# A change to a kernel

A Trainium2 kernel in raw Bass. Each change is traced through the code before it is run; then its result is given, and at the end why.

## The inputs

From the reference program:

~~~python
kernel_name = 'mk_gnn_ffn_d1_gnn_r8_7fe556'
~~~

The reference program's inputs, by name, type and shape:

~~~text
x: float32 [6250, 512]
src: int32 [106250]
dst: int32 [106250]
L0_gnn_W_self: float32 [512, 512]
L0_gnn_b_self: float32 [512]
L0_gnn_W_neigh: float32 [512, 512]
L0_gnn_gamma: float32 [512]
L0_gnn_beta: float32 [512]
L0_gnn_alpha: float32 []
L0_ffn_w_gate: float32 [1408, 512]
L0_ffn_w_up: float32 [1408, 512]
L0_ffn_w_down: float32 [512, 1408]
~~~

## The kernel

This version passes the check below. Parts that the changes do not touch are left out, as marked.

~~~python
from contextlib import ExitStack
import numpy as np
import concourse.bass as bass
from concourse import mybir
ALU = mybir.AluOpType
ACT = mybir.ActivationFunctionType
F32 = mybir.dt.float32
F16 = mybir.dt.float16
I32 = mybir.dt.int32
AX = mybir.AxisListType
RMAX = bass.bass_isa.ReduceOp.max
P = 128
EPS = 1e-5
XSCALE = 1024.0
RSQRT_GUESS = float(0x5F1FFFF9 - (1 << 31))
RSQRT_FIRST, RSQRT_GAIN = 2.38924456, 0.703952253
EXPONENT_BITS = 0x7F800000
TWICE_BIAS_BITS = float(0x7F000000)
STEPS = 18
PER_LOAD = 3
LOADS = STEPS // PER_LOAD
TICKS = 18
BIG = float(1 << 17)
FAR = 20000.0
def after(eng, s, n):
    if n > 0:
        eng.wait_ge(s, n)
def build(nc, x, src, dst, W_self, b_self, W_neigh, gamma, beta, alpha, w_gate, w_up, w_down, out):
    N, D = x.shape
    E = src.shape[0]
    FFN = w_gate.shape[0]
    KT = D // P
    FT = FFN // P
    NG = FT * KT
    BLOCKS = -(-N // P)
    LAST = N - (BLOCKS - 1) * P
    PASS = STEPS * P
    EP = 125
    SEG = 17
    EROW = E // EP
    NSEG = EROW // SEG
    assert EP * NSEG * SEG == E
    GROUP = 7
    GROUPS = BLOCKS // GROUP
    assert GROUP * GROUPS == BLOCKS
    SIZE = [1] + [4] * 12
    FIRST = [sum(SIZE[:c]) for c in range(len(SIZE))]
    CHUNKS = len(SIZE)
    assert sum(SIZE) == BLOCKS
    CHUNK_OF = [c for c in range(CHUNKS) for _ in range(SIZE[c])]
    HELD_X, HELD_Y = 8, KT
    HELD = HELD_X + HELD_Y + FT
    HELD_BLOCKS = [7, 10, 12, 15, 18, 20, 23, 26, 28, 31, 34, 36] + list(range(BLOCKS - FT, BLOCKS))
    assert len(HELD_BLOCKS) == HELD
    NTH_HELD = {b: d for d, b in enumerate(HELD_BLOCKS)}
    LATER = [b for b in range(BLOCKS) if b not in NTH_HELD]
    NTH_LATER = {b: n for n, b in enumerate(LATER)}
    LATER_AT = [3, 6, 9, 12]
    HELD_IN = [5, 5, 5, 4, 4]
    HELD_FIRST = 4
    assert sum(HELD_IN) == HELD and HELD_BLOCKS[0] >= len(HELD_IN) + 2
    HELD_AT = {}
# ... lines 63 to 67 left out
        for n, quarter in enumerate(quarters[ahead:]):
            HELD_AT.setdefault((t, 2 + n * 16 // len(quarters[ahead:])), []).append(quarter)
        d += count
    LANES = 5
    sums_left = [(c, kind, i, w) for c in range(CHUNKS)
                 for kind, n in (("up", FT), ("down", 2)) for i in range(n) for w in range(2)]
    FSTEPS, BEFORE, in_bank, turn = [], {}, [None] * LANES, 0
    while sums_left or any(in_bank):
        turn += 1
        for bank_of in range(LANES):
            if turn < bank_of:
                continue
            held_sums, g = in_bank[bank_of] or (None, 0)
            if held_sums is None or g == (KT if held_sums[1] == "up" else FT):
                in_bank[bank_of] = None
                if not sums_left:
                    continue
                if held_sums:
                    BEFORE[sums_left[0]] = held_sums
                held_sums, g = sums_left.pop(0), 0
            c, kind, i, w = held_sums
            FSTEPS.append((c, kind, i, g, w, bank_of))
            in_bank[bank_of] = (held_sums, g + 1)
    SID = {key[:5]: s for s, key in enumerate(FSTEPS)}
    NSTEPS = len(FSTEPS)
    TAKES = {}
    for s, (c, kind, i, g, w, bank_of) in enumerate(FSTEPS):
        if kind == "down":
            TAKES.setdefault((c, g), s)
    AT = {}
    FEWER, MORE, EVEN = 29.2, 37.2, 35.2
    pos = 5.06
    for s, (c, kind, i, g, w, bank_of) in enumerate(FSTEPS):
        if c and (kind, i, g, w) == ("up", 0, 0, 0):
            pos = max(pos, FIRST[c] + SIZE[c] + 1 + 16.2 / TICKS, 7.1)
        t, k = int(pos), int((pos - int(pos)) * TICKS)
        AT.setdefault((t, k), []).append(s)
        pace = EVEN if t >= BLOCKS - FT else FEWER if t in NTH_LATER else MORE
        pos += 2.05 / 132 if c == 0 else SIZE[c] / 4 / pace
    SLOTS = int(pos) + 1
    for t in range(2, BLOCKS + 2):
        c = CHUNK_OF[t - 2]
# ... lines 110 to 112 left out
    SLOT_OF = {s: t for (t, k), steps in AT.items() for s in steps}
    AGG_AT = [[] for _ in range(TICKS)]
    for j in range(STEPS):
        AGG_AT[2 + j * (TICKS - 2) // STEPS].append(j)
    def is_last(kind, g):
        return g == (KT if kind == "up" else FT) - 1
    BY_VECTOR, NTH = {}, {}
    counts, products = [0, 0], 0
    for s, (c, kind, i, g, w, bank_of) in enumerate(FSTEPS):
# ... lines 122 to 124 left out
            counts[by] += 1
            BY_VECTOR[s], NTH[s] = by, counts[by]
    HIGH_AT = {SID[c, "up", f, KT - 1, 1] + 3: (c, f) for c in range(CHUNKS) for f in range(FT)}
    LOW_AT = {SID[c, "up", f, KT - 1, 1] + 6: (c, f) for c in range(CHUNKS) for f in range(FT)}
    DN_NTH = {key: n + 1 for n, key in enumerate(sorted(
        ((c, i, w) for c in range(CHUNKS) for i in range(2) for w in range(2)),
        key=lambda key: SID[key[0], "down", key[1], FT - 1, key[2]]))}
    assert [SID[c, "up", f, KT - 1, 0] for c in range(CHUNKS) for f in range(FT)] == sorted(
        SID[c, "up", f, KT - 1, 0] for c in range(CHUNKS) for f in range(FT))
    LAST_DOWN = [max(SID[c, "down", i, FT - 1, w] for i in range(2) for w in range(2)) for c in range(CHUNKS)]
    assert len(HIGH_AT) == len(LOW_AT) == CHUNKS * FT and max(LOW_AT) < NSTEPS
    ends = [SID[c, "up", f, KT - 1, 1] for c in range(CHUNKS) for f in range(FT)]
    assert all(b - a > 6 for a, b in zip(ends, ends[2:])), [b - a for a, b in zip(ends, ends[2:])]
    AT_OF = {s: at for at, steps in AT.items() for s in steps}
    for (c, g), s in TAKES.items():
        assert s > SID[c, "up", g, KT - 1, 1] + 6
    for s, (c, f) in HIGH_AT.items():
        assert not c or s >= max(SID[c - 1, "down", i, f, w] for i in range(2) for w in range(2))
    TURN_AT, ADD_AT = {}, {}
    room = [(t, k) for t in range(SLOTS) for k in ((2, 16) if t < BLOCKS + 2 else (2, 6, 10, 14))]
    for c in range(CHUNKS - 1):
        for j in range(SIZE[c]):
# ... lines 147 to 151 left out
    def last_use_of_x1T(c):
        return max(SID[c, "up", i, KT - 1, w] for i in range(FT) for w in range(2)) + 1
    def last_use_of_hT(c, f):
        return max(SID[c, "down", i, f, w] for i in range(2) for w in range(2)) + 1
    RANGES_FROM = 9
    TILE_AT, TURN_TILE_AT = {}, {}
# ... lines 158 to 165 left out
    TILE_BLOCK = {n: at for at, tiles in TILE_AT.items() for n in tiles}
    PIECES = [(0, 0, 16), (0, 16, NG), (1, 0, 24), (1, 24, NG)] + [(2, FT * i, FT * i + FT) for i in range(KT)]
    PIECE_AT = {}
# ... lines 169 to 173 left out
    table = nc.dram_tensor("node_table", (BLOCKS * P, 2 * D), F16, kind="Internal").ap()
    own_rows = nc.dram_tensor("own_rows", ((BLOCKS + 1) * P, D), F32, kind="Internal").ap()
    BIAS = BLOCKS * P
    xnt_rows = nc.dram_tensor("xnt_rows", (BLOCKS * P, D), F32, kind="Internal").ap()
    src_pad = nc.dram_tensor("src_pad", (E + PASS,), I32, kind="Internal").ap()
    dst_pad = nc.dram_tensor("dst_pad", (E + PASS,), F32, kind="Internal").ap()
    with ExitStack() as ctx:
        def sb(name, shape, dt):
            return ctx.enter_context(nc.sbuf_tensor(name, shape, dt))
        def bank(name):
            return ctx.enter_context(nc.psum_tensor(name, [P, 512], F32))
        def sem(name):
            return ctx.enter_context(nc.semaphore(name))
# ... lines 187 to 195 left out
        HSR = 3
# ... lines 197 to 201 left out
        wself = sb("wself", [P, KT, D], F32)
        XJR = 1
        xj = sb("xj", [P, XJR, KT, P], F32)
# ... lines 205 to 246 left out
        osc = sb("osc", [P, 1], F32)
        idx_o = sb("idx_o", [P, STEPS], I32)
        dstv_o = sb("dstv_o", [P, STEPS], F32)
        agg_ps, tr_ps, own_ps = bank("agg_ps"), bank("tr_ps"), bank("own_ps")
        f_ps = [bank(f"f_ps{i}") for i in range(LANES)]
        rows32 = rows[:, :, :].rearrange("p a b -> p (a b)").bitcast(F32).rearrange("p (a b) -> p a b", b=D)
        xgroup = [rows32[:, 0:GROUP], rows32[:, GROUP:2 * GROUP], x1[:, 0:GROUP]]
        XLAST = rows32[:, 2 * GROUP]
# ... lines 255 to 261 left out
        WTR = 3
        wtern = hsxflat[:, 4 * D:7 * D].rearrange("p (n g k) -> p n g k", n=WTR, g=KT)
        work16 = work[:, :, :].rearrange("p a b -> p (a b)").bitcast(F16).rearrange("p (a b) -> p a b", b=2 * D)
        YR = 5
        ystage = [work16[:, i] for i in range(3)] + [hsxflat[:, i * D:(i + 2) * D] for i in (8, 10)]
        XTR = 3
# ... lines 268 to 271 left out
        def xb(i):
            return XLAST if i == BLOCKS - 1 else xgroup[(i // GROUP) % 3][:, i % GROUP]
        def xnT(i):
            return held[NTH_HELD[i]] if i in NTH_HELD else xnT_ring[NTH_LATER[i] % XTR]
# ... lines 276 to 278 left out
        tern32 = tern[:, :, :, :].rearrange("p w g k -> p w (g k)").bitcast(F32)
        hit = [tern32[0:EP, w, 0:BLOCKS * NSEG].rearrange("p (b s) -> p b s", b=BLOCKS) for w in (1, 2)]
        YB = 4
        t_ps, w_ps, y_ps = [agg_ps, tr_ps], [f_ps[4], own_ps], f_ps
        h, t2, neg, x1s = work[:, 0], work[:, 1], work[:, 2], work[:, 3]
        outb = [work[:, 4], work[:, 5]]
        HSDR = 4
        hsd = [acc[:, i // 2, i % 2] for i in range(HSDR)]
        LOADED = [(0, 1), (1, 2), (2, 4), (4, 7)] + [(GROUP * g, GROUP * g + GROUP) for g in range(1, GROUPS)]
        STAT = [(0, 2)] + LOADED[2:]
# ... lines 289 to 306 left out
        ld_xj = [sem(f"ld_xj{i}") for i in range(XJR)]
# ... lines 308 to 311 left out
        v_dl, v_hot, v_degs, v_inv, v_h0, v_chain, v_t2, v_xx, v_x1, v_n1, v_lo1, v_hsd, v_own = (
            sem(n) for n in ("v_dl", "v_hot", "v_degs", "v_inv", "v_h0", "v_chain", "v_t2", "v_xx", "v_x1", "v_n1", "v_lo1", "v_hsd",
                             "v_own"))
        p_used, p_deg, p_t1, p_sd, p_own, p_ff, p_t4 = (
            sem(n) for n in ("p_used", "p_deg", "p_t1", "p_sd", "p_own", "p_ff", "p_t4"))
# ... lines 317 to 320 left out
            sem(n) for n in ("o_ld", "o_hot", "o_rows", "o_used", "o_agg", "o_hs", "o_sum", "o_st", "o_dl", "o_inv"))
        sp_turn, pool_turn = sem("sp_turn"), sem("pool_turn")
        def out_bank(b):
            return own_ps if b >= FIRST[-1] and (b - FIRST[-1]) % 2 else tr_ps
        EARLY = len(HELD_IN)
        def sums(b):
            return f_ps[0] if b < EARLY and b % 2 else agg_ps
        def held_bank(d):
            return f_ps[(2 + d) % 4] if d < HELD_FIRST else f_ps[2 + d % 2]
        def ups(c, f):
            return c * FT + f
        block_ctx = ctx.enter_context(nc.Block())
        @block_ctx.sync
        def _(sp):
            def load_x(g):
                lo, hi = LOADED[g]
                hi = min(hi, BLOCKS - 1)
                buf = xgroup[(lo // GROUP) % 3][:, lo % GROUP:lo % GROUP + hi - lo]
                if lo >= 3 * GROUP:
                    sp.wait_ge(a_xn, lo - 2 * GROUP)
                sp.dma_start(buf, x[lo * P:hi * P, :].rearrange("(t p) d -> p t d", p=P)).then_inc(ld_x[g], 16)
            by_tile = [w.rearrange("(i p) (g k) -> p i g k", p=P, k=P) for w in (w_gate, w_up, w_down)]
            def load_piece(q):
                w, lo, hi = PIECES[q]
                if w:
                    sp.wait_ge(v_cmp, (w - 1) * FT + (hi - 1) // KT + 1)
                groups = KT if w < 2 else FT
                sp.dma_start(wstage[:, lo:hi].rearrange("p (i g) k -> p i g k", g=groups),
                             by_tile[w][:, lo // groups:hi // groups]).then_inc(ld_w[q], 16)
# ... lines 350 to 356 left out
            def load_edges(b):
                if b >= 2:
                    sp.wait_ge(gathered[LOADS - 1], (b - 1) * 16 * PER_LOAD)
                    sp.wait_ge(v_dl, b - 1)
                at = sp.value_load(rangei[0:1, b:b + 1], min_val=0, max_val=E)
                sp.dma_start(idx[:, b % 2, :], src_pad[bass.ds(at, PASS)].rearrange("(p e) -> p e", p=P)).then_inc(
                    ld_idx[b % 2], 16)
                sp.dma_start(dstv[:, b % 2, :], dst_pad[bass.ds(at, PASS)].rearrange("(p e) -> p e", p=P)).then_inc(
                    ld_dv[b % 2], 16)
            def load_once(i):
# ... lines 367 to 386 left out
                if i == 8:
                    sp.dma_start(wself[:, :, :], W_self.rearrange("(k p) n -> p k n", p=P)).then_inc(ld_self, 16)
                if i == BLOCKS - 5:
                    sp.wait_ge(ld_pads, 64)
# ... lines 391 to 393 left out
            def store_table(i):
                sp.wait_ge(a_yhi, i + 1)
                sp.wait_ge(v_ylo, i + 1)
                sp.dma_start(table[i * P:(i + 1) * P, :], ystage[i % YR]).then_inc(st_y[i % YR], 16)
            def store_turned(i):
                n = NTH_LATER[i]
                sp.wait_ge(a_xnT, i + 1)
                sp.dma_start(xnt_rows[i * P:(i + 1) * P, :], xnT(i).rearrange("p k n -> p (k n)")).then_inc(st_xt[n % XTR], 16)
# ... lines 402 to 415 left out
            for i in range(XTR):
                sp.wait_ge(st_xt[i], 16 * len(range(i, len(LATER), XTR)))
            sp.wait_ge(st_bias, 16)
            sp.wait_ge(p_tern, 3 * FT)
# ... lines 420 to 449 left out
            def begun(b):
                at = sp.value_load(rangei[0:1, 3 * BLOCKS + 1 + b:3 * BLOCKS + 2 + b], min_val=0, max_val=BIAS)
                return own_rows[bass.ds(at, P), :]
            def load_own(b):
                if b >= HSR:
                    sp.wait_ge(v_x1, b - HSR + 1)
                n = LAST if b == BLOCKS - 1 else P
                sp.dma_start(hsx[:, b % HSR, 0:D], own_rows[b * P:(b + 1) * P, :] if b in NTH_HELD else begun(b)).then_inc(
                    ld_own[b % HSR], 16)
                sp.dma_start(hsx[0:n, b % HSR, D:], x[b * P:b * P + n, :]).then_inc(ld_own[b % HSR], 16)
            def load_turned(b):
                n = NTH_LATER[b]
                after(sp, p_own, n - XJR + 1)
                sp.dma_start(xj[:, n % XJR].rearrange("p k n -> p (k n)"), xnt_rows[b * P:(b + 1) * P, :]).then_inc(
                    ld_xj[n % XJR], 16)
            def load_held(d):
                after(sp, st_hsd[d % HSDR], 16 * (d // HSDR))
                sp.dma_start(hsd[d % HSDR], begun(HELD_BLOCKS[d])).then_inc(ld_hsd[d % HSDR], 16)
            def store_held(d):
                sp.wait_ge(v_hsd, d + 1)
                b = HELD_BLOCKS[d]
                sp.dma_start(own_rows[b * P:(b + 1) * P, :], hsd[d % HSDR]).then_inc(st_hsd[d % HSDR], 16)
            def next_held(d):
                store_held(d)
                if d >= 1 and d + HSDR - 1 < HELD:
                    load_held(d + HSDR - 1)
            def store_out(b):
                sp.wait_ge(v_out, b + 1)
                n = LAST if b == BLOCKS - 1 else P
                sp.dma_start(out[b * P:b * P + n, :], outb[b % 2][0:n]).then_inc(st_out[b % 2], 16)
# ... lines 480 to 485 left out
            for t in range(SLOTS):
# ... lines 487 to 489 left out
                if t == len(HELD_IN):
                    for i in range(HSDR):
                        sp.wait_ge(st_hsd[i], 16 * len(range(i, HELD, HSDR)))
                for k in range(TICKS):
                    for d, quarter in HELD_AT.get((t, k), ()):
                        if quarter == KT - 1:
                            next_held(d)
                    if k == 3 and t + 2 < BLOCKS:
                        load_edges(t + 2)
                    if k == 13 and t + 1 in NTH_LATER:
                        load_turned(t + 1)
                    if k == 14 and t + 2 < BLOCKS:
                        load_own(t + 2)
                    if (t, k) in ADD_AT:
                        store_out(ADD_AT[t, k])
            for b in range(FIRST[-1], BLOCKS):
                store_out(b)
            for i in range(2):
                sp.wait_ge(st_out[i], 16 * len(range(i, BLOCKS, 2)))
        @block_ctx.gpsimd
        def _(pool):
# ... lines 511 to 529 left out
            def tern_tile(n):
                pool.wait_ge(v_cmp, n + 1)
                after(pool, p_tern, n - WTR + 1)
                pool.tensor_tensor(wtern[:, n % WTR], wcmp[:, n % 2, 0], wcmp[:, n % 2, 1], ALU.subtract).then_inc(pool_tern, 1)
# ... lines 534 to 544 left out
            for i in range(YR):
                pool.wait_ge(st_y[i], 16 * len(range(i, BLOCKS, YR)))
            def gather_load(of, load, s):
                for j in range(load * PER_LOAD, (load + 1) * PER_LOAD):
                    pool.indirect_dma_start(
                        out=rows[:, j, :], out_offset=None, in_=table[:, :],
                        in_offset=bass.IndirectOffsetOnAxis(ap=of[:, j:j + 1], axis=0)).then_inc(s, 16)
            def overflow():
                passes = pool.alloc_register("pool_passes")
# ... lines 554 to 578 left out
        def _(pe):
            pe.sem_inc(o_used, 1)
            pe.wait_ge(pool_c, 4)
            def turn0(i):
                pe.wait_ge(a_xn, i + 1)
                after(pe, a_xnT, i - 1)
                for k in range(KT):
                    mm = pe.transpose(t_ps[i % 2][:, k * P:(k + 1) * P], xn[i % 3][:, k * P:(k + 1) * P], identf[:, :])
                mm.then_inc(p_t0, 1)
            def product(to, turned_rows, weight, k):
                return pe.matmul(to[:, :], turned_rows[:, k, :], weight[:, k, :], start=(k == 0), stop=(k == KT - 1),
                                 skip_group_check=True)
            def turn_weights(n):
                pe.wait_ge(pool_tern, n + 1)
                after(pe, a_tern, n - 1)
                for g in range(KT):
                    mm = pe.matmul(w_ps[n % 2][:, g * P:(g + 1) * P], wtern[:, n % WTR, g, :], ident[:, :],
                                   start=True, stop=True)
                mm.then_inc(p_tern, 1)
# ... lines 598 to 648 left out
            def degree(b):
                pe.wait_ge(v_degs, 3 * (b + 1))
                after(pe, v_lo1, b - 2)
                after(pe, v_out, turned_back[0])
                pe.matmul(tr_ps[:, 0:1], degs[:, :], ones[:, 0:1], start=True, stop=True).then_inc(p_deg, 1)
            def sum_step(b, j):
                agg = sums(b)
                if j == 0:
                    pe.wait_ge(v_hot, b + 1)
                    after(pe, v_h0, b - 1 if b < EARLY else b)
                    if b == 1:
                        pe.wait_ge(v_hsd, HELD_FIRST)
                if j % PER_LOAD == 0:
                    pe.wait_ge(gathered[j // PER_LOAD], (b + 1) * 16 * PER_LOAD)
                pe.matmul(agg[:, :], hot[:, b % 2, :, j], rows[:, j, 0:D], start=(j == 0), stop=False,
                          skip_group_check=True)
                mm = pe.matmul(agg[:, :], hot[:, b % 2, :, j], rows[:, j, D:2 * D], start=False, stop=(j == STEPS - 1),
                               skip_group_check=True)
                if j % PER_LOAD == PER_LOAD - 1:
                    mm.then_inc(p_used, 1)
            def held_part(d, k):
                if k == 0:
                    after(pe, v_hsd, d - 1)
                mm = product(held_bank(d), held[d], wself, k)
                if k == KT - 1:
                    mm.then_inc(p_sd, 1)
            def own_part(b, k):
                n = NTH_LATER[b]
                if k == 0:
                    after(pe, v_own, n)
                    pe.wait_ge(ld_xj[n % XJR], 16 * (n // XJR + 1))
                mm = product(own_ps, xj[:, n % XJR], wself, k)
                if k == KT - 1:
                    mm.then_inc(p_own, 1)
            def turn_x1(b):
                pe.wait_ge(a_x1s, b + 1)
                after(pe, v_lo1, b)
                after(pe, v_out, turned_back[0])
                pe.wait_ge(v_inv, min(b + 3, BLOCKS))
                for k in range(KT):
                    mm = pe.transpose(tr_ps[:, k * P:(k + 1) * P], x1s[:, k * P:(k + 1) * P], identf[:, :])
                mm.then_inc(p_t1, 1)
            turned_back = [0]
            def turn_out(b, at):
                c = CHUNK_OF[b]
                t = b - FIRST[c]
                pe.wait_ge(a_dn, KT * (c + 1))
                after(pe, v_out, b if c < CHUNKS - 1 or t == 0 else b - 1)
                pe.wait_ge(v_lo1, min(at[0] - 2 + (at[1] > 11), BLOCKS))
                pe.wait_ge(v_inv, min(at[0] + (at[1] > 6), BLOCKS))
                turned_back[0] = b + 1
                for k in range(KT):
                    mm = pe.transpose(out_bank(b)[:, k * P:(k + 1) * P], yT[:, k, t * P:(t + 1) * P], identf[:, :])
                mm.then_inc(p_t4, 1)
            def step(s):
                c, kind, i, g, w, bank_of = FSTEPS[s]
                width = SIZE[c] * P
                to = f_ps[bank_of][:, 0:width]
                up = kind == "up"
                if g:
                    before = SID[c, kind, i, g - 1, w]
                    if BY_VECTOR[before]:
                        pe.wait_ge(v_scaled, NTH[before])
                    else:
                        pe.wait_ge(a_scaled, NTH[before])
                elif (c, kind, i, w) not in BEFORE:
                    pe.wait_ge(v_hsd, HELD)
                    pe.wait_ge(v_h0, EARLY)
                else:
                    pc, pkind, pi, pw = BEFORE[c, kind, i, w]
                    if pkind == "down":
                        pe.wait_ge(a_dn, DN_NTH[pc, pi, pw])
                    elif pw == 0:
                        pe.wait_ge(a_silu, ups(pc, pi) + 1)
                    else:
                        pe.wait_ge(v_h, ups(pc, pi) + 1)
                if up:
                    if g == 0 and w == 0 and i == 0:
                        last = FIRST[c] + SIZE[c]
                        pe.wait_ge(v_lo1, last)
# ... lines 729 to 736 left out
                pe.matmul(to, lhs, parts[0], start=g == 0, stop=False, skip_group_check=True)
                pe.matmul(to, lhs, parts[1], start=False, stop=True, skip_group_check=True).then_inc(p_ff, 1)
            pe.wait_ge(a_yhi, BLOCKS)
            pe.wait_ge(v_ylo, BLOCKS)
            pe.wait_ge(v_scl, 1)
            pe.wait_ge(ld_self, 16)
            for t in range(SLOTS):
# ... lines 744 to 747 left out
                for k in range(TICKS):
# ... lines 749 to 756 left out
                            sum_step(t, j)
                    if k == 11 and 0 <= t - 2 < BLOCKS:
                        turn_x1(t - 2)
                    if t in NTH_LATER and k in LATER_AT:
                        own_part(t, LATER_AT.index(k))
                    for d, part in HELD_AT.get((t, k), ()):
                        held_part(d, part)
# ... lines 764 to 766 left out
        def _(act):
            def stat_group(i):
                return next(g for g, (lo, hi) in enumerate(STAT) if i < hi)
            def normalised(i):
                act.wait_ge(v_stat, stat_group(i) + 1)
                after(act, p_t0, i - 2)
                act.activation(xn[i % 3], xb(i), ACT.Identity, bias=nmr[:, i:i + 1], scale=rstd[:, i:i + 1]).then_inc(a_xn, 1)
            def turned(i):
                act.wait_ge(p_t0, i + 1)
                if i in NTH_LATER:
                    n = NTH_LATER[i]
                    if n >= XTR:
                        act.wait_ge(p_y, LATER[n - XTR] + 1)
                        act.wait_ge(st_xt[n % XTR], 16 * (n // XTR))
                elif NTH_HELD[i] >= HELD_X + HELD_Y:
                    act.wait_ge(v_cmp, 2 * FT + NTH_HELD[i] - HELD_X - HELD_Y + 1)
                act.activation(xnT(i).rearrange("p k n -> p (k n)"), t_ps[i % 2][:, :], ACT.Copy).then_inc(a_xnT, 1)
            def y_high(i):
                act.wait_ge(p_y, i + 1)
                after(act, st_y[i % YR], 16 * (i // YR))
                if i == 0:
                    act.wait_ge(v_osc, 1)
                act.activation(ystage[i % YR][:, 0:D], y_ps[i % YB][:, :], ACT.Copy, scale=osc[:, 0:1]).then_inc(a_yhi, 1)
            def keep_weights(n):
                w, i = divmod(n, FT)
                act.wait_ge(p_tern, n + 1)
                if n == FT:
                    act.wait_ge(v_rng, 1)
                act.activation(tern[:, w, i * KT:(i + 1) * KT, :].rearrange("p g k -> p (g k)"), w_ps[n % 2][:, :],
                               ACT.Copy).then_inc(a_tern, 1)
# ... lines 797 to 808 left out
            def step(s):
# ... lines 810 to 814 left out
                if not is_last(kind, g):
                    if not BY_VECTOR[s]:
                        act.wait_ge(p_ff, s + 1)
                        act.activation(ps, ps, ACT.Copy, scale=ratio[:, w if up else 2, j:j + 1]).then_inc(a_scaled, 1)
                elif up and w == 0:
                    u = ups(c, i)
                    act.wait_ge(p_ff, s + 1)
                    after(act, v_h, u - 1)
                    if u == 0:
                        for n in range(HSDR):
                            act.wait_ge(st_hsd[n], 16 * len(range(n, HELD, HSDR)))
                    act.activation(acc[:, 0, u % 2, 0:width], ps, ACT.Silu, scale=scl[:, 0, j:j + 1]).then_inc(a_silu, 1)
                elif not up:
                    act.wait_ge(p_ff, s + 1)
                    after(act, p_t4, FIRST[c])
                    act.activation(yT[:, 2 * i + w, 0:width], ps, ACT.Copy, scale=scl[:, 2, j:j + 1]).then_inc(a_dn, 1)
                if s in HIGH_AT:
# ... lines 832 to 834 left out
                    if hc:
                        act.wait_ge(p_ff, last_use_of_hT(hc - 1, f))
                    else:
                        act.wait_ge(p_sd, HELD)
                    act.activation(hT[:, 0, f, 0:width], acc[:, 1, u % 2, 0:width], ACT.Copy).then_inc(a_hi, 1)
            def residual(b):
                act.wait_ge(ld_own[b % HSR], 32 * (b // HSR + 1))
                act.activation(hsx[:, b % HSR, D:], hsx[:, b % HSR, D:], ACT.Identity, bias=nmr[:, b:b + 1],
                               scale=rstd1[:, b:b + 1]).then_inc(a_xx, 1)
            def slope(b):
                act.wait_ge(v_t2, b + 1)
                after(act, v_xx, b)
                act.activation(neg, t2, ACT.Relu, scale=-1.0).then_inc(a_neg, 1)
            def norm_x1(b):
                act.wait_ge(v_n1, b + 1)
                after(act, p_t1, b)
                act.activation(x1s, x1[:, b % X1R], ACT.Identity, bias=nmn[:, 0:1], scale=rsn[:, 1:2]).then_inc(a_x1s, 1)
            def high_x1(b):
                c = CHUNK_OF[b]
                act.wait_ge(p_t1, b + 1)
                if c >= 2:
                    act.wait_ge(p_ff, last_use_of_x1T(c - 2))
                elif b == 0:
                    act.wait_ge(p_sd, HELD_X)
                n = (b - FIRST[c]) * P
                act.activation(x1T[:, c % 2, 0, :, n:n + P], tr_ps[:, :].rearrange("p (k n) -> p k n", k=KT), ACT.Copy,
                               scale=XSCALE).then_inc(a_hi1, 1)
# ... lines 862 to 874 left out
        def _(dve):
            dve.sem_inc(o_sum, 1)
            linked = [0]
            def link(ins):
                ins.then_inc(v_pro, 1)
                linked[0] += 1
                dve.wait_ge(v_pro, linked[0])
            def block_stats(b):
                src_ = xb(b)
                link(dve.bn_stats(st6p[:, :], src_))
                link(dve.bn_aggr(mv[:, b, :], st6p[:, :]))
# ... lines 886 to 901 left out
            def largest_weight():
                dve.wait_ge(ld_neigh, 16)
                dve.tensor_reduce(wmax[:, 0:1], wneigh.rearrange("p k d -> p (k d)"), AX.X, ALU.max,
                                  apply_absolute_value=True).then_inc(v_wmax, 1)
            def table_scale():
                dve.wait_ge(pool_w, 1)
                link(dve.tensor_scalar(fsc[:, 0, :], wmaxa[:, :], 1e-30, None, ALU.max))
                link(dve.reciprocal(fsc[:, 1, :], fsc[:, 0, :]))
                link(dve.tensor_scalar(fsc[:, 2, :].bitcast(I32), fsc[:, 1, :].bitcast(I32), EXPONENT_BITS, None, ALU.bitwise_and))
                link(dve.tensor_scalar(osc[:, :], fsc[:, 2, :], 2.0 ** 6, None, ALU.mult))
                dve.sem_inc(v_osc, 1)
            def y_low(i):
                dve.wait_ge(a_yhi, i + 1)
                dve.scalar_tensor_tensor(out=ystage[i % YR][:, D:2 * D], in0=y_ps[i % YB][:, :], scalar=osc[:, 0:1],
                                         in1=ystage[i % YR][:, 0:D], op0=ALU.mult, op1=ALU.subtract).then_inc(v_ylo, 1)
            def over_blocks(v):
                return v[0:EP, None, :].broadcast_to((EP, BLOCKS, NSEG))
            def over_segs(v):
                return v[0:EP, :, None].broadcast_to((EP, BLOCKS, NSEG))
            def edge_ranges(i):
# ... lines 922 to 945 left out
                if i == RANGES_FROM + 7:
                    dve.tensor_reduce(ranges[0:EP, BLOCKS:2 * BLOCKS], hit[1], AX.X, ALU.max).then_inc(v_rng, 1)
                if i == RANGES_FROM + 15:
                    dve.wait_ge(pool_rng, 1)
# ... lines 950 to 978 left out
            def largest_scales():
                dve.tensor_reduce(fmax[:, 0:1], scl[:, 0, :], AX.X, ALU.max)
                dve.tensor_reduce(fmax[:, 1:2], scl[:, 1, :], AX.X, ALU.max).then_inc(v_fmax, 1)
# ... lines 982 to 994 left out
            def one_hot(b):
                dve.wait_ge(ld_dv[b % 2], 16 * (b // 2 + 1))
                after(dve, v_hot, b)
                dve.tensor_scalar(dstl[:, :], dstv[:, b % 2, :], base_m[:, b:b + 1], None, ALU.subtract).then_inc(v_dl, 1)
                dve.wait_ge(v_dl, b + 1)
                after(dve, p_used, (b - 1) * LOADS)
                dve.tensor_tensor(hot[:, b % 2, :, :], dstl[:, None, :].broadcast_to((P, P, STEPS)), node_j[:, :, :],
                                  ALU.is_equal).then_inc(v_hot, 1)
            def count_edges(b):
                dve.wait_ge(v_hot, b + 1)
                after(dve, p_deg, b)
                for lo, hi in ((0, 44), (44, 88), (88, P)):
                    with nc.allow_low_precision(reason="whole numbers up to STEPS"):
                        dve.tensor_reduce(degs[:, lo:hi], hot[:, b % 2, lo:hi, :], AX.X, ALU.add).then_inc(v_degs, 1)
                    yield
            for b in range(2):
# ... lines 1011 to 1054 left out
            def overflow():
# ... lines 1056 to 1059 left out
                with dve.If(any_ > 0):
                    with dve.Fori(0, BLOCKS) as b:
                        beyond = dve.value_load(rangei[0:1, bass.ds(b + 2 * BLOCKS, 1)], min_val=0, max_val=E)
                        with dve.If(beyond > 0):
# ... lines 1064 to 1074 left out
                            dve.wait_ge(o_agg, m + 1)
                            dve.tensor_scalar(inv[:, 0:1], own_ps[:, 0:1], 1.0, osc[:, 0:1], ALU.max, ALU.mult).then_inc(o_inv, 1)
                            dve.wait_ge(o_inv, m * 2 + 1)
                            dve.reciprocal(inv[:, 1:2], inv[:, 0:1]).then_inc(o_inv, 1)
                            dve.wait_ge(o_inv, m * 2 + 2)
                            dve.wait_ge(o_hs, m * 16 + 16)
                            dve.scalar_tensor_tensor(out=hsx[:, 0, 0:D], in0=agg_ps[:, :], scalar=inv[:, 1:2], in1=hsx[:, 0, 0:D],
                                                     op0=ALU.mult, op1=ALU.add).then_inc(o_sum, 1)
                            dve.reg_add(blocks_, blocks_, 1)
            chained = [0]
            def chain(ins):
                ins.then_inc(v_chain, 1)
                chained[0] += 1
            def chain_done():
                after(dve, v_chain, chained[0])
            def degree_ratio(b):
                dve.wait_ge(p_deg, b + 1)
                after(dve, v_h0, b - 1)
                chain_done()
                chain(dve.tensor_scalar(inv[:, 2:3], tr_ps[:, 0:1], 1.0, osc[:, 0:1], ALU.max, ALU.mult))
                chain_done()
                dve.reciprocal(inv[:, b % 2:b % 2 + 1], inv[:, 2:3]).then_inc(v_inv, 1)
            def held_own(d):
                dve.wait_ge(p_sd, d + 1)
                dve.wait_ge(ld_hsd[d % HSDR], 16 * (d // HSDR + 1))
                dve.tensor_tensor(hsd[d % HSDR], held_bank(d)[:, :], hsd[d % HSDR], ALU.add).then_inc(v_hsd, 1)
            def add_own(b):
                dve.wait_ge(p_own, NTH_LATER[b] + 1)
                dve.wait_ge(ld_own[b % HSR], 32 * (b // HSR + 1))
                own_ = hsx[:, b % HSR, 0:D]
                dve.tensor_tensor(own_, own_ps[:, :], own_, ALU.add).then_inc(v_own, 1)
            def add_out(b):
                dve.wait_ge(p_t4, b + 1)
                after(dve, st_out[b % 2], 16 * (b // 2))
                dve.tensor_tensor(outb[b % 2], out_bank(b)[:, :], x1[:, b % X1R], ALU.add).then_inc(v_out, 1)
            def step(s):
                c, kind, i, g, w, bank_of = FSTEPS[s]
# ... lines 1112 to 1115 left out
                if not is_last(kind, g):
                    if BY_VECTOR[s]:
                        dve.wait_ge(p_ff, s + 1)
                        dve.tensor_scalar(ps, ps, ratio[:, w if up else 2, j:j + 1], None, ALU.mult).then_inc(v_scaled, 1)
                elif up and w == 1:
                    u = ups(c, i)
                    dve.wait_ge(p_ff, s + 1)
                    dve.wait_ge(a_silu, u + 1)
                    after(dve, a_hi, u - 1)
                    after(dve, v_hlo, u - 1)
                    dve.scalar_tensor_tensor(out=acc[:, 1, u % 2, 0:width], in0=ps, scalar=scl[:, 1, j:j + 1],
                                             in1=acc[:, 0, u % 2, 0:width], op0=ALU.mult, op1=ALU.mult).then_inc(v_h, 1)
                if s in LOW_AT:
                    lc, f = LOW_AT[s]
                    u, width = ups(lc, f), SIZE[lc] * P
                    dve.wait_ge(a_hi, u + 1)
                    dve.tensor_tensor(hT[:, 1, f, 0:width], acc[:, 1, u % 2, 0:width], hT[:, 0, f, 0:width],
                                      ALU.subtract).then_inc(v_hlo, 1)
            def low_x1(b):
                c = CHUNK_OF[b]
                n = (b - FIRST[c]) * P
                dve.wait_ge(a_hi1, b + 1)
                dve.scalar_tensor_tensor(out=x1T[:, c % 2, 1, :, n:n + P], in0=tr_ps[:, :].rearrange("p (k n) -> p k n", k=KT),
                                         scalar=XSCALE, in1=x1T[:, c % 2, 0, :, n:n + P], op0=ALU.mult,
                                         op1=ALU.subtract).then_inc(v_lo1, 1)
            def norms(t):
# ... lines 1142 to 1145 left out
                if first:
                    dve.wait_ge(p_used, LOADS * (b + 1))
                    dve.wait_ge(v_inv, b + 1)
                    if b in NTH_LATER:
                        dve.wait_ge(v_own, NTH_LATER[b] + 1)
                    else:
                        dve.wait_ge(ld_own[b % HSR], 32 * (b // HSR + 1))
                    after(dve, v_t2, b)
                    dve.scalar_tensor_tensor(out=h, in0=agg[:, :], scalar=inv[:, b % 2:b % 2 + 1], in1=own_[:, 0:D], op0=ALU.mult,
                                             op1=ALU.add).then_inc(v_h0, 1)
                    yield
                    dve.wait_ge(v_h0, b + 1)
# ... lines 1158 to 1194 left out
                if first:
# ... lines 1196 to 1200 left out
                    dve.scalar_tensor_tensor(out=t2, in0=h, scalar=rsn[:, 0:1], in1=beta_b[:, :], op0=ALU.mult,
                                             op1=ALU.add).then_inc(v_t2, 1)
                    yield
                if t + 1 < BLOCKS:
# ... lines 1205 to 1208 left out
                if first:
                    dve.wait_ge(a_neg, b + 1)
                    dve.wait_ge(a_xx, b + 1)
                    dve.scalar_tensor_tensor(out=own_[:, D:], in0=neg, scalar=neg_alpha[:, 0:1], in1=own_[:, D:], op0=ALU.mult,
                                             op1=ALU.add).then_inc(v_xx, 1)
                    yield
                    dve.wait_ge(v_xx, b + 1)
                    after(dve, v_out, b - X1R + 1)
                    dve.scalar_tensor_tensor(out=x1[:, b % X1R], in0=t2, scalar=0.0, in1=own_[:, D:], op0=ALU.max,
                                             op1=ALU.add).then_inc(v_x1, 1)
                    yield
                if first:
# ... lines 1221 to 1227 left out
            for t in range(SLOTS):
# ... lines 1229 to 1232 left out
                for k in range(TICKS):
# ... lines 1234 to 1239 left out
                    next(part, None)
                    if k == 9 and 0 < t < BLOCKS:
                        degree_ratio(t)
                    if k == 16 and t in NTH_LATER:
                        add_own(t)
                    for d, quarter in HELD_AT.get((t, k), ()):
                        if quarter == KT - 1:
# ... lines 1247 to 1251 left out
_INS = ["x", "src", "dst", "L0_gnn_W_self", "L0_gnn_b_self", "L0_gnn_W_neigh", "L0_gnn_gamma", "L0_gnn_beta",
        "L0_gnn_alpha", "L0_ffn_w_gate", "L0_ffn_w_up", "L0_ffn_w_down"]
def kernel(**inputs):
# ... lines 1255 to 1258 left out
    for name in _INS:
# ... lines 1260 to 1263 left out
        args.append(nc.dram_tensor(f"in_{name}", a.shape, mybir.dt.from_np(a.dtype), kind="ExternalInput").ap())
    shape = np.shape(inputs["x"])
    args.append(nc.dram_tensor("out_nodes", shape, F32, kind="ExternalOutput").ap())
# ... lines 1267 to 1270 left out
~~~

## The check

Each version is built for the chip and then run in the instruction-level simulator with its race detector on. The run must end, and the outputs must be finite and agree with the reference within bounds. A version can fail by a data race, a semaphore race, a deadlock, NaN or inf, wrong values, a read of memory that it has not written, or a refusal by the build. The simulator fills memory that was never written with NaN and refuses most reads of bytes that still belong to an earlier tile.

## Change 1, to the kernel above

~~~diff
--- before.py
+++ after.py
@@ -68,42 +68,49 @@
         for n, quarter in enumerate(quarters[ahead:]):
             HELD_AT.setdefault((t, 2 + n * 16 // len(quarters[ahead:])), []).append(quarter)
         d += count
-    LANES = 5
+    LANES = 6
+    FROM_LANES = 5
+    GROUPS_OF = {"up": KT, "down": FT, "own": KT}
     sums_left = [(c, kind, i, w) for c in range(CHUNKS)
                  for kind, n in (("up", FT), ("down", 2)) for i in range(n) for w in range(2)]
+    own_left = [b for b in LATER if b >= FROM_LANES]
     FSTEPS, BEFORE, in_bank, turn = [], {}, [None] * LANES, 0
+    AT = {}
+    PACE, EVEN = 38.0, 35.0
+    pos = 5.06
     while sums_left or any(in_bank):
         turn += 1
         for bank_of in range(LANES):
             if turn < bank_of:
                 continue
             held_sums, g = in_bank[bank_of] or (None, 0)
-            if held_sums is None or g == (KT if held_sums[1] == "up" else FT):
+            if held_sums is None or g == GROUPS_OF[held_sums[1]]:
                 in_bank[bank_of] = None
-                if not sums_left:
+                if own_left and own_left[0] - 0.75 <= pos:
+                    b = own_left.pop(0)
+                    job = (CHUNK_OF[b], "own", b, 0)
+                elif sums_left:
+                    job = sums_left.pop(0)
+                else:
                     continue
                 if held_sums:
-                    BEFORE[sums_left[0]] = held_sums
-                held_sums, g = sums_left.pop(0), 0
+                    BEFORE[job] = held_sums
+                held_sums, g = job, 0
             c, kind, i, w = held_sums
+            if c and (kind, i, g, w) == ("up", 0, 0, 0):
+                pos = max(pos, FIRST[c] + SIZE[c] + 1 + 16.2 / TICKS, 7.1)
+            t, k = int(pos), int((pos - int(pos)) * TICKS)
+            AT.setdefault((t, k), []).append(len(FSTEPS))
             FSTEPS.append((c, kind, i, g, w, bank_of))
             in_bank[bank_of] = (held_sums, g + 1)
+            pos += (2 if kind == "own" else SIZE[c] / 4) / (PACE if t < BLOCKS - FT else EVEN)
+    assert not own_left
     SID = {key[:5]: s for s, key in enumerate(FSTEPS)}
     NSTEPS = len(FSTEPS)
     TAKES = {}
     for s, (c, kind, i, g, w, bank_of) in enumerate(FSTEPS):
         if kind == "down":
             TAKES.setdefault((c, g), s)
-    AT = {}
-    FEWER, MORE, EVEN = 29.2, 37.2, 35.2
-    pos = 5.06
-    for s, (c, kind, i, g, w, bank_of) in enumerate(FSTEPS):
-        if c and (kind, i, g, w) == ("up", 0, 0, 0):
-            pos = max(pos, FIRST[c] + SIZE[c] + 1 + 16.2 / TICKS, 7.1)
-        t, k = int(pos), int((pos - int(pos)) * TICKS)
-        AT.setdefault((t, k), []).append(s)
-        pace = EVEN if t >= BLOCKS - FT else FEWER if t in NTH_LATER else MORE
-        pos += 2.05 / 132 if c == 0 else SIZE[c] / 4 / pace
     SLOTS = int(pos) + 1
     for t in range(2, BLOCKS + 2):
         c = CHUNK_OF[t - 2]
@@ -115,7 +122,7 @@
     for j in range(STEPS):
         AGG_AT[2 + j * (TICKS - 2) // STEPS].append(j)
     def is_last(kind, g):
-        return g == (KT if kind == "up" else FT) - 1
+        return g == FT - 1 if kind == "down" else g == KT - 1 or kind == "own"
     BY_VECTOR, NTH = {}, {}
     counts, products = [0, 0], 0
     for s, (c, kind, i, g, w, bank_of) in enumerate(FSTEPS):
@@ -125,7 +132,8 @@
             counts[by] += 1
             BY_VECTOR[s], NTH[s] = by, counts[by]
     HIGH_AT = {SID[c, "up", f, KT - 1, 1] + 3: (c, f) for c in range(CHUNKS) for f in range(FT)}
-    LOW_AT = {SID[c, "up", f, KT - 1, 1] + 6: (c, f) for c in range(CHUNKS) for f in range(FT)}
+    ends = [SID[c, "up", f, KT - 1, 1] for c in range(CHUNKS) for f in range(FT)]
+    LOW_AT = {a + min(6, b - a - 1): divmod(u, FT) for u, (a, b) in enumerate(zip(ends, ends[2:] + [NSTEPS + 6] * 2))}
     DN_NTH = {key: n + 1 for n, key in enumerate(sorted(
         ((c, i, w) for c in range(CHUNKS) for i in range(2) for w in range(2)),
         key=lambda key: SID[key[0], "down", key[1], FT - 1, key[2]]))}
@@ -133,13 +141,14 @@
         SID[c, "up", f, KT - 1, 0] for c in range(CHUNKS) for f in range(FT))
     LAST_DOWN = [max(SID[c, "down", i, FT - 1, w] for i in range(2) for w in range(2)) for c in range(CHUNKS)]
     assert len(HIGH_AT) == len(LOW_AT) == CHUNKS * FT and max(LOW_AT) < NSTEPS
-    ends = [SID[c, "up", f, KT - 1, 1] for c in range(CHUNKS) for f in range(FT)]
-    assert all(b - a > 6 for a, b in zip(ends, ends[2:])), [b - a for a, b in zip(ends, ends[2:])]
+    assert all(b - a > 4 for a, b in zip(ends, ends[2:]))
     AT_OF = {s: at for at, steps in AT.items() for s in steps}
     for (c, g), s in TAKES.items():
-        assert s > SID[c, "up", g, KT - 1, 1] + 6
+        assert s > max(low for low, of in LOW_AT.items() if of == (c, g))
     for s, (c, f) in HIGH_AT.items():
         assert not c or s >= max(SID[c - 1, "down", i, f, w] for i in range(2) for w in range(2))
+    assert all(AT_OF[s] < (i, 15) and AT_OF[s] > (i - 1, 1)
+               for s, (c, kind, i, g, w, bank_of) in enumerate(FSTEPS) if kind == "own")
     TURN_AT, ADD_AT = {}, {}
     room = [(t, k) for t in range(SLOTS) for k in ((2, 16) if t < BLOCKS + 2 else (2, 6, 10, 14))]
     for c in range(CHUNKS - 1):
@@ -247,7 +256,7 @@
         osc = sb("osc", [P, 1], F32)
         idx_o = sb("idx_o", [P, STEPS], I32)
         dstv_o = sb("dstv_o", [P, STEPS], F32)
-        agg_ps, tr_ps, own_ps = bank("agg_ps"), bank("tr_ps"), bank("own_ps")
+        agg_ps, tr_ps = bank("agg_ps"), bank("tr_ps")
         f_ps = [bank(f"f_ps{i}") for i in range(LANES)]
         rows32 = rows[:, :, :].rearrange("p a b -> p (a b)").bitcast(F32).rearrange("p (a b) -> p a b", b=D)
         xgroup = [rows32[:, 0:GROUP], rows32[:, GROUP:2 * GROUP], x1[:, 0:GROUP]]
@@ -279,7 +288,8 @@
         tern32 = tern[:, :, :, :].rearrange("p w g k -> p w (g k)").bitcast(F32)
         hit = [tern32[0:EP, w, 0:BLOCKS * NSEG].rearrange("p (b s) -> p b s", b=BLOCKS) for w in (1, 2)]
         YB = 4
-        t_ps, w_ps, y_ps = [agg_ps, tr_ps], [f_ps[4], own_ps], f_ps
+        own_ps = f_ps[LANES - 1]
+        t_ps, w_ps, y_ps = [agg_ps, tr_ps], [f_ps[4], f_ps[5]], f_ps
         h, t2, neg, x1s = work[:, 0], work[:, 1], work[:, 2], work[:, 3]
         outb = [work[:, 4], work[:, 5]]
         HSDR = 4
@@ -321,12 +331,17 @@
             sem(n) for n in ("o_ld", "o_hot", "o_rows", "o_used", "o_agg", "o_hs", "o_sum", "o_st", "o_dl", "o_inv"))
         sp_turn, pool_turn = sem("sp_turn"), sem("pool_turn")
         def out_bank(b):
-            return own_ps if b >= FIRST[-1] and (b - FIRST[-1]) % 2 else tr_ps
+            return agg_ps if b >= FIRST[-1] and (b - FIRST[-1]) % 2 else tr_ps
         EARLY = len(HELD_IN)
         def sums(b):
             return f_ps[0] if b < EARLY and b % 2 else agg_ps
         def held_bank(d):
             return f_ps[(2 + d) % 4] if d < HELD_FIRST else f_ps[2 + d % 2]
+        def turned_used(eng, b):
+            if b < FROM_LANES:
+                eng.wait_ge(p_own, NTH_LATER[b] + 1)
+            else:
+                eng.wait_ge(p_ff, SID[CHUNK_OF[b], "own", b, KT - 1, 0] + 1)
         def ups(c, f):
             return c * FT + f
         block_ctx = ctx.enter_context(nc.Block())
@@ -459,7 +474,8 @@
                 sp.dma_start(hsx[0:n, b % HSR, D:], x[b * P:b * P + n, :]).then_inc(ld_own[b % HSR], 16)
             def load_turned(b):
                 n = NTH_LATER[b]
-                after(sp, p_own, n - XJR + 1)
+                if n:
+                    turned_used(sp, LATER[n - 1])
                 sp.dma_start(xj[:, n % XJR].rearrange("p k n -> p (k n)"), xnt_rows[b * P:(b + 1) * P, :]).then_inc(
                     ld_xj[n % XJR], 16)
             def load_held(d):
@@ -496,8 +512,12 @@
                             next_held(d)
                     if k == 3 and t + 2 < BLOCKS:
                         load_edges(t + 2)
-                    if k == 13 and t + 1 in NTH_LATER:
+                    if k == 13 and t + 1 in NTH_LATER and t + 1 <= FROM_LANES:
                         load_turned(t + 1)
+                    for s in AT.get((t, k), ()):
+                        c, kind, i, g, w, bank_of = FSTEPS[s]
+                        if (kind, g) == ("own", KT - 1) and NTH_LATER[i] + 1 < len(LATER):
+                            load_turned(LATER[NTH_LATER[i] + 1])
                     if k == 14 and t + 2 < BLOCKS:
                         load_own(t + 2)
                     if (t, k) in ADD_AT:
@@ -705,6 +725,9 @@
                 width = SIZE[c] * P
                 to = f_ps[bank_of][:, 0:width]
                 up = kind == "up"
+                if kind == "own" and g:
+                    product(f_ps[bank_of], xj[:, NTH_LATER[i] % XJR], wself, g).then_inc(p_ff, 1)
+                    return
                 if g:
                     before = SID[c, kind, i, g - 1, w]
                     if BY_VECTOR[before]:
@@ -714,14 +737,22 @@
                 elif (c, kind, i, w) not in BEFORE:
                     pe.wait_ge(v_hsd, HELD)
                     pe.wait_ge(v_h0, EARLY)
+                    if bank_of == LANES - 1:
+                        pe.wait_ge(v_own, FROM_LANES)
                 else:
                     pc, pkind, pi, pw = BEFORE[c, kind, i, w]
-                    if pkind == "down":
+                    if pkind == "own":
+                        pe.wait_ge(v_own, NTH_LATER[pi] + 1)
+                    elif pkind == "down":
                         pe.wait_ge(a_dn, DN_NTH[pc, pi, pw])
                     elif pw == 0:
                         pe.wait_ge(a_silu, ups(pc, pi) + 1)
                     else:
                         pe.wait_ge(v_h, ups(pc, pi) + 1)
+                if kind == "own":
+                    pe.wait_ge(ld_xj[NTH_LATER[i] % XJR], 16 * (NTH_LATER[i] // XJR + 1))
+                    product(f_ps[bank_of], xj[:, NTH_LATER[i] % XJR], wself, g).then_inc(p_ff, 1)
+                    return
                 if up:
                     if g == 0 and w == 0 and i == 0:
                         last = FIRST[c] + SIZE[c]
@@ -757,7 +788,7 @@
                             sum_step(t, j)
                     if k == 11 and 0 <= t - 2 < BLOCKS:
                         turn_x1(t - 2)
-                    if t in NTH_LATER and k in LATER_AT:
+                    if t in NTH_LATER and t < FROM_LANES and k in LATER_AT:
                         own_part(t, LATER_AT.index(k))
                     for d, part in HELD_AT.get((t, k), ()):
                         held_part(d, part)
@@ -824,7 +855,7 @@
                         for n in range(HSDR):
                             act.wait_ge(st_hsd[n], 16 * len(range(n, HELD, HSDR)))
                     act.activation(acc[:, 0, u % 2, 0:width], ps, ACT.Silu, scale=scl[:, 0, j:j + 1]).then_inc(a_silu, 1)
-                elif not up:
+                elif kind == "down":
                     act.wait_ge(p_ff, s + 1)
                     after(act, p_t4, FIRST[c])
                     act.activation(yT[:, 2 * i + w, 0:width], ps, ACT.Copy, scale=scl[:, 2, j:j + 1]).then_inc(a_dn, 1)
@@ -1099,10 +1130,11 @@
                 dve.wait_ge(ld_hsd[d % HSDR], 16 * (d // HSDR + 1))
                 dve.tensor_tensor(hsd[d % HSDR], held_bank(d)[:, :], hsd[d % HSDR], ALU.add).then_inc(v_hsd, 1)
             def add_own(b):
-                dve.wait_ge(p_own, NTH_LATER[b] + 1)
+                turned_used(dve, b)
                 dve.wait_ge(ld_own[b % HSR], 32 * (b // HSR + 1))
                 own_ = hsx[:, b % HSR, 0:D]
-                dve.tensor_tensor(own_, own_ps[:, :], own_, ALU.add).then_inc(v_own, 1)
+                in_bank_ = own_ps if b < FROM_LANES else f_ps[FSTEPS[SID[CHUNK_OF[b], "own", b, 0, 0]][5]]
+                dve.tensor_tensor(own_, in_bank_[:, :], own_, ALU.add).then_inc(v_own, 1)
             def add_out(b):
                 dve.wait_ge(p_t4, b + 1)
                 after(dve, st_out[b % 2], 16 * (b // 2))
@@ -1125,6 +1157,8 @@
                     after(dve, v_hlo, u - 1)
                     dve.scalar_tensor_tensor(out=acc[:, 1, u % 2, 0:width], in0=ps, scalar=scl[:, 1, j:j + 1],
                                              in1=acc[:, 0, u % 2, 0:width], op0=ALU.mult, op1=ALU.mult).then_inc(v_h, 1)
+                if (kind, g) == ("own", KT - 1):
+                    add_own(i)
                 if s in LOW_AT:
                     lc, f = LOW_AT[s]
                     u, width = ups(lc, f), SIZE[lc] * P
@@ -1240,7 +1274,7 @@
                     next(part, None)
                     if k == 9 and 0 < t < BLOCKS:
                         degree_ratio(t)
-                    if k == 16 and t in NTH_LATER:
+                    if k == 16 and t in NTH_LATER and t < FROM_LANES:
                         add_own(t)
                     for d, quarter in HELD_AT.get((t, k), ()):
                         if quarter == KT - 1:
~~~

### Trace

1. Hunks in order. The scheduler has six lanes and places "own" jobs (blocks ≥ 5) among the up/down sums; `AT` is built inline. `is_last` treats every own step as last. `LOW_AT` offset becomes `min(6, b - a - 1)`, with new asserts. Bank `own_ps` becomes `f_ps[5]`, and `w_ps[1]` follows. `out_bank` uses `agg_ps`. `turned_used` waits on `p_own` or `p_ff`. SP loads the next `xj` at an own job's last step. PE `step` gains own matmuls, ACT narrows to "down", and DVE calls `add_own` from `step`.

2. Banks. `agg_ps`, `tr_ps` and six lanes make 8 banks, the whole of PSUM; before it was 3 + 5. No SBUF tile grows.

3. Constants. `SIZE` gives BLOCKS = 49. `HELD_IN` sums to 23 and HELD = 8 + KT + FT, so with KT = 4, FT = 11. `LATER` is 0..6, 8, 9, 11, 13, 14, 16, 17, 19, 21, 22, 24, 25, 27, 29, 30, 32, 33, 35, 37; `own_left` begins at 5.

4. Can a lane be reused without a wait? `BEFORE[job] = held_sums` is set whenever the lane held something. A lane turns None only once `sums_left` is empty, long after own 37. First uses wait `v_hsd` HELD and `v_h0` EARLY; lane 5 also waits `v_own` 5, which is `add_own(4)`, the last reader of `own_ps`. Own 5 opens lane 0, where block 3's sum was last read at `v_h0` 4, so 5 covers it. After an own job the successor waits `v_own` NTH+1, incremented in `own_left` order.

5. `xj` has one slot. Would PE hang if own b+1 step 0 preceded own b step 3? PE would wait `ld_xj`, whose load SP issues only after `p_ff` of own b step 3. Nothing in the start test `own_left[0] - 0.75 <= pos` forbids overlap, so the schedule has to be run.

6. First turns: lane 0 has own 5 in turns 1 to 4, its last step at pos ≈ 5.26, tick (5,4). In the same turn lane 4 is first used with pos ≈ 5.33 ≥ 5.25 and takes own 6, after own 5 step 3 in list order. SP's `load_turned(6)` at (5,4) waits only for that step, so PE stalls but continues.

7. Later pairs. Chunk 1 opens at turn 20 with pos 7.1. Own 8 runs turns 24–27 (from ≈ 7.42); own 9 starts turn 32 (≈ 8.39). Own 11 starts ≈ 10.39, then chunk 2 pushes pos to 10.9; its last step is ≈ 11.35, below the limit 11.83. Own 13 runs turns 53–56 (≈ 12.37), own 14 from turn 59 (≈ 13.48).

8. Own 16 runs turns 72–75; own 17 starts turn 76 (≈ 16.27), the tightest, still after step 3. Own 21 runs 100–103, 22 from 105; 24 runs 119–122, 25 from 123; 29 runs 147–150, 30 from 153; 32 runs 166–169, 33 from 170. No pair overlaps, and each job lies between (i-1,1) and (i,15). Even if rounding moves a start by a lane, the order of 16 and 17 or 24 and 25 holds, because the lane finishing step 3 comes first.

9. `xj` contents: load n+1 waits `p_ff` ≥ SID+1 of step 3. Matmuls complete in program order, per the Trainium skill's TensorE page, so all four reads are done. PE has passed the earlier `ld_xj` wait before that, so only one DMA at a time feeds that semaphore and full counts of 16 are waited for. Block 5 is loaded at (4,13) under `p_own` ≥ 5.

10. Counting of `p_ff`: each own step increments once, like every other step's final matmul, so `s + 1` still holds for ACT and DVE. Own steps are not scaled: `is_last` is true, and PE returns before the `v_scaled`/`a_scaled` waits. Lines 122–124 (the counting) and the head of each `step` are left out; nothing printed contradicts this.

11. SP ordering: does its new blocking wait starve anyone? At (t,k) it waits for PE's step at the same tick. PE then needs edges loaded at slot t-2 and `hsx` loaded at (b-2,14), both earlier in SP's stream. `add_own(b)` is never before (b-1,1), hence behind `load_own(b)`, which needs `v_x1` of block b-3.

12. `add_own` before the norm: the norm waits `v_own` NTH+1 and runs in a later slot for block b; own steps end before (b,15), so the increment precedes the wait on DVE. The `hsx` slot is protected by the `ld_own` wait and `v_x1`.

13. `LOW_AT`: are low and high still ordered? When a down ends one turn before four ups start, ends two apart can differ by only 5 steps: low falls at +4, high at +3. DVE still waits `a_hi` ≥ u+1. `acc[:, 1, u % 2]` is rewritten at the end of u+2, after that low; `v_hlo` ≥ u-1 covers it. The assert wants > 4, so 5 satisfies it.

14. `x1T` ring: chunk c-2's ups must finish by block FIRST[c]'s slot +2. Chunk 1 ends ≈ 10.31 against slot 11, chunk 5 ≈ 26.79 against slot 27, chunk 6 ≈ 30.82 against slot 31. Each comes before the tick of `turn_x1` (k = 11), which must itself precede `high_x1`.

15. `out_bank` on `agg_ps` for blocks 46 and 48: PE waits `a_dn` of the last chunk, and its ups waited `v_lo1` ≥ 49, which follows `v_h0` 49, the last DVE read of `agg_ps`. Block 48's reuse waits `v_out` ≥ 47, that is, block 46 has been read.

16. Operands: own matmuls read SBUF `xj` and `wself` into one full bank; DVE adds one PSUM and one SBUF input. Both fit the PSUM rules the Trainium skill gives. Own groups use a whole bank of their own, so `start` clears no other open sum.

17. Forecast: the riskiest new access is the single `xj` slot shared by consecutive own jobs; `turned_used(sp, LATER[n - 1])` protects its bytes and the traced job order keeps the wait satisfiable. No fault was found in the printed lines, so the version is expected to pass; the remaining doubt is in the left-out placement lines and their asserts.

Verdict before the run: it passes the check (chance of passing: 77 in 100).

### Result

The version deadlocked.

~~~text
DeadlockException: Deadlock detected!
simulate(): machine quiescent with 33 timeline(s) still parked — deadlock:
  core 0 I-1037: parked on SemWait { wait: SyncWait { sync_type: semaphore, id: 198, ant_name: Some("p_ff"), wait_mode: sem_ge_imm, wait_value: Some(10), wait_reg: None }, receive_overhead_ns: 0 }
  core 0 I-15632: parked on SemWait { wait: SyncWait { sync_type: semaphore, id: 198, ant_name: Some("p_ff"), wait_mode: sem_ge_imm, wait_value: Some(11), wait_reg: None }, receive_overhead_ns: 4 }
  core 0 I-21051: parked on SemWait { wait: SyncWait { sync_type: semaphore, id: 198, ant_name: Some("p_ff"), wait_mode: sem_ge_imm, wait_value: Some(10), wait_reg: None }, receive_overhead_ns: 11 }
  core 0 I-2788: parked on SemWait { wait: SyncWait { sync_type: semaphore, id: 193, ant_name: Some("p_used"), wait_mode: sem_ge_imm, wait_value: Some(32), wait_reg: None }, receive_overhead_ns: 8 }
  core 0 I-6791: parked on SemWait { wait: SyncWait { sync_type: semaphore, id: 163, ant_name: Some("ld_xj0"), wait_mode: sem_ge_imm, wait_value: Some(112), wait_reg: None }, receive_overhead_ns: 29 }
[cut]
~~~

## Trying a fix

Step 6 starts own 6 one turn late. After s=7, `pos` is 5.06 + 3·2/38 + 5·0.25/38 = 5.2508. This passes `own_left[0] - 0.75 <= pos` (5.25), so lane 3 takes own 6 at s=8; own 5's step 3 is s=9. PE parks at s=8 on `ld_xj0` 112 (n=6). That load waits in `load_turned(6)` for `p_ff` 10, which s=9 supplies behind PE's wait. The other `p_ff` 10 is likely DVE's `add_own(5)`; ACT's s=10 wants 11, and `p_used` 32 follows from PE's halt. The message is cut thereafter. The new start test is at fault: one `xj` slot needs disjoint own jobs. Guarding there covers every pair; dropping SP's wait would overwrite live bytes.

~~~diff
--- before.py
+++ after.py
@@ -87,5 +87,6 @@
             if held_sums is None or g == GROUPS_OF[held_sums[1]]:
                 in_bank[bank_of] = None
-                if own_left and own_left[0] - 0.75 <= pos:
+                own_open = any(taken and taken[0][1] == "own" and taken[1] < KT for taken in in_bank)
+                if own_left and own_left[0] - 0.75 <= pos and not own_open:
                     b = own_left.pop(0)
                     job = (CHUNK_OF[b], "own", b, 0)
~~~

Own 6 now starts at s=13 in lane 4, after s=9, so `p_ff` 10 arrives and its load can land. It swaps places with one up sum of equal length, so lane phases and later positions should stay as traced. No semaphore count or memory total changes. The remaining risk is a later fault that the early deadlock hid, such as one in the left-out placement or scaling lines; it is moderate. Chance of passing: 73 in 100.

The patched version passed the check.

The run confirms that the guard removes the deadlock and that no second fault was hidden in the simulator; the patched version was not run on a chip. It cures the fault: an own job now opens only once the previous one's last step is placed, the order that one `xj` slot needs. The line that waits for `p_used` 32 is left out; the increment it lacks is placed at tick (5,6), behind PE's wait at (5,4).

## Why change 1 failed

A wait must not depend, even through another engine, on an increment queued behind it on the same engine; here the dependence runs through SP's load of the one `xj` slot. Before the change `own_part` ran all groups of one block within its own slot, at `LATER_AT`, so two blocks never interleaved. A chip would hang as well (not run); the Trainium skill's hang page lists unsatisfiable semaphore waits as a cause.

The trace in hindsight. Step 5 asked the right question, but step 6 answered it wrongly: "In the same turn lane 4 is first used with pos ≈ 5.33 ≥ 5.25 and takes own 6". It assumed that lane 3 still received an up sum, without testing the condition when that lane opened in turn 3, where `pos` is over the threshold by 0.0008.

In the failing version own 5's last step therefore sits at about 5.303, tick (5,5), not 5.26 and (5,4); in the patched version it does sit at (5,4), as step 6 had it. Step 8's "No pair overlaps" is false for the first pair. The turn numbers of steps 7 and 8 do not suffer from this: own 6 and the up sum it displaces both last four turns, and chunk 1 resets `pos` to 7.1 at turn 20 either way.

Step 11 listed PE's needs from SP as edges and `hsx`, omitting the `xj` load, which closes the cycle. Step 6's "PE stalls but continues" is false as well, and so is step 17's "the traced job order keeps the wait satisfiable", which rests on it.

To carry over. When a generated schedule shares a one-slot buffer between jobs in several lanes, test the start condition at every lane opening with exact sums, and confirm that the previous job's last use has a lower step index than the next job's first wait.
